# A change to a kernel

A Trainium2 kernel in raw Bass. Each change is traced through the code before it is run; then its result is given, and at the end why.

## The inputs

From the reference program:

~~~python
kernel_name = 'mk_macaron_d1_jaxref_r8_6d3c77'
~~~

The reference program's inputs, by name, type and shape:

~~~text
L0_attn_x: float32 [16, 256, 128]
L0_attn_ln_w: float32 [128]
L0_attn_ln_b: float32 [128]
L0_attn_w_q: float32 [128, 128]
L0_attn_w_kv: float32 [128, 256]
L0_attn_w_o: float32 [128, 128]
L0_attn_theta: float32 []
L0_ffn_router_w: float32 [64, 128]
L0_ffn_correction_bias: float32 [64]
L0_ffn_up_w: float32 [64, 128, 64]
L0_ffn_down_w: float32 [64, 64, 128]
L0_ffn_shared_up_w: float32 [128, 256]
L0_ffn_shared_down_w: float32 [256, 128]
~~~

## The kernel

This version passes the check below. Parts that the changes do not touch are left out, as marked.

~~~python
from contextlib import ExitStack
import concourse.bass as bass
import numpy as np
from concourse import mybir
F32 = mybir.dt.float32
F32R = mybir.dt.float32r
I32 = mybir.dt.int32
ALU = mybir.AluOpType
ACT = mybir.ActivationFunctionType
AX_X = mybir.AxisListType.X
P = 128
D = 128
TOKENS = 4096
TILE = 512
SUB = TILE // P
TILES = TOKENS // TILE
E = 64
I_MOE = 64
G = 8
GE = E // G
TOPK_GROUP = 4
SCALE = 2.5
I_SHARED = 256
RC = E * I_MOE // P
ROWS = P // E
SC = I_SHARED // P
NC = RC + SC
LAG = 5
BY_VECTOR = (3, 10)
BY_POOL = tuple(c for c in range(NC) if c not in BY_VECTOR)
PIECES = [(0, 8), (8, 16), (16, 24), (24, NC)]
EPS = 1e-5
T = 256
BATCHES = TOKENS // T
BS = T // P
HEADS = 16
HD = 8
ND = 5
NF = ND + 1
VW = D + HEADS
EXT = 12
NEG = -3.0e38
TWO_PI = 6.283185307179586
TWO_PI_PARTS = (6.28125, 0.0019350051879882812, 3.0199159819567e-07)
ROUND = 12582912.0
PI_BELOW = 3.1415925
def bc(ap, axis, shape):
    return ap.unsqueeze(axis).to_broadcast(shape)
class Own:
    def __init__(self, eng, sem):
        self.eng, self.sem, self.n = eng, sem, 0
    def done(self, instruction):
        self.n += 1
        instruction.then_inc(self.sem, 1)
        self.eng.wait_ge(self.sem, self.n)
    def clear(self):
        if self.n:
            self.eng.sem_clear(self.sem)
            self.n = 0
class Step:
    def __init__(self, h, u):
        self.h, self.u, self.n = h, u, 2 * h + u
    def next(self):
        return Step(self.h, 1) if self.u == 0 else Step(self.h + 1, 0)
    def prev(self):
        return Step(self.h, 0) if self.u == 1 else Step(self.h - 1, 1)
def wait(eng, sem, value):
    if not isinstance(value, int) or value > 0:
        eng.wait_ge(sem, value)
def rsqrt_estimate(v, own, y, a):
    own.done(v.tensor_scalar(y.bitcast(I32), a.bitcast(I32), -0.5, float(0x5F3759DF), ALU.mult, ALU.add))
def rsqrt_newton(v, own, y, tmp, a):
    own.done(v.tensor_tensor(tmp, y, y, ALU.mult))
    own.done(v.scalar_tensor_tensor(out=tmp, in0=tmp, scalar=-0.5, in1=a, op0=ALU.mult, op1=ALU.mult))
    own.done(v.scalar_tensor_tensor(out=y, in0=tmp, scalar=1.5, in1=y, op0=ALU.add, op1=ALU.mult))
def build(nc, x, ln_w, ln_b, w_q, w_qs, w_k, w_ks, w_v, w_o, theta, router_wT, bias, up_w, down_w,
          s_up, s_down, ident_in, lower_in, shift_in, mask_in, pos_in, base_in, sign_in, out):
    x1 = nc.dram_tensor("x_after_ffn1", (TOKENS, D), F32).ap()
    x2 = nc.dram_tensor("x_after_attn", (TOKENS, D), F32).ap()
    with ExitStack() as ctx:
        def sb(name, shape, dt=F32):
            return ctx.enter_context(nc.sbuf_tensor(name, shape, dt))
        def sem(name):
            return ctx.enter_context(nc.semaphore(name))
        banks = ctx.enter_context(nc.psum_tensor("banks", [P, 8, 512], F32))
        bank = [banks[:, i] for i in range(8)]
        up_hi = sb("up_hi", [P, NC, P], F32R)
        up_lo = sb("up_lo", [P, NC, P], F32R)
        down_hi = sb("down_hi", [P, NC, P], F32R)
        down_lo = sb("down_lo", [P, NC, P], F32R)
        up_raw = sb("up_raw", [P, NC, P])
        down_raw = sb("down_raw", [P, NC, P])
        rw = sb("rw", [P, E])
        biasB = sb("biasB", [P, E])
        ident = sb("ident", [P, P])
        lower = sb("lower", [P, G, G])
        wq = sb("wq", [P, 2, D])
        wkv = sb("wkv", [P, 3, D])
        wo = sb("wo", [P, D])
        lnw = sb("lnw", [P, 1])
        lnb = sb("lnb", [P, 1])
        shift = sb("shift", [P, ND - 1, P], F32R)
        mask = sb("mask", [P, NF, VW])
        ones = sb("ones", [P, P])
        th = sb("th", [P, 8])
        xt = sb("xt", [P, 2, SUB, D])
        xo = sb("xo", [P, 2, SUB, D])
        stats = sb("stats", [P, SUB, 6])
        mv = sb("mv", [P, SUB, 2])
        small = sb("small", [P, 8, SUB])
        xn = sb("xn", [P, SUB, D])
        xTf = sb("xTf", [P, TILE])
        xT_hi = sb("xT_hi", [P, 2, TILE], F32R)
        xT_lo = sb("xT_lo", [P, 2, TILE], F32R)
        root = sb("root", [P, 2, TILE])
        scores = sb("scores", [P, SUB, E])
        sfc = sb("sfc", [P, SUB * G, GE])
        hi1 = sb("hi1", [P, SUB * G, 4])
        lo1 = sb("lo1", [P, SUB * G, 4])
        hi2 = sb("hi2", [P, SUB * G, 2])
        lo2 = sb("lo2", [P, SUB * G, 2])
        mn = sb("mn", [P, SUB * G, 2])
        gsc = sb("gsc", [P, SUB, G])
        cmpb = sb("cmpb", [P, SUB, G, G])
        gmask = sb("gmask", [P, SUB * G])
        top8 = sb("top8", [P, SUB, 8])
        rest = sb("rest", [P, SUB, E])
        cmpa, comb = rest[:].rearrange("p s (g e) -> p s g e", e=G), rest
        guess = sb("guess", [P, SUB, E])
        tmp_c = sb("tmp_c", [P, SUB, E])
        cc = sb("cc", [P, SUB, E, ROWS])
        NH, NR, NG, NP = 4, 4, 4, 6
        work = sb("work", [P, (NR + NG) * TILE])
        cuts = [work[:, k * TILE:(k + 1) * TILE] for k in range(NR + NG)]
        r, g = cuts[0:NR], cuts[NR:]
        g_hi = sb("g_hi", [P, NP, TILE], F32R)
        g_lo = sb("g_lo", [P, NP, TILE], F32R)
        acc = xn[:].rearrange("p s d -> p (s d)")
        tabs = sb("tabs", [P, 4, T])
        tab_k = tabs[:, 0:2].rearrange("p s (w d) -> p s w d", w=2)
        tab_q = tabs[:, 2:4]
        trig = sb("trig", [P, 4, 2, T])
        warm = sb("warm", [P, 1])
        th_hi = sb("th_hi", [P, 1], F32R)
        def room(raw, shapes):
            flat, at, views = raw, 0, []
            for names, dims in shapes:
                n = int(np.prod(list(dims.values())))
                views.append(flat[:, at:at + n].rearrange(f"p ({names}) -> p {names}", **dims))
                at += n
            return views
        pair = ("u s d", dict(u=2, s=BS, d=D))
        xa, xr, xs, hn, hT, q_parts, qr, k_parts = room(down_raw[:].rearrange("p c d -> p (c d)"), [
            pair, pair, pair, pair, ("u t", dict(u=2, t=T)), ("w t", dict(w=2, t=T)), ("u t", dict(u=2, t=T)),
            ("s w d", dict(s=BS, w=2, d=D))])
        qf, at, atT = room(up_raw[:].rearrange("p c d -> p (c d)"), [("u f t", dict(u=2, f=NF, t=T)), pair, ("u t", dict(u=2, t=T))])
        a_stats = sb("a_stats", [P, BS, 6])
        a_mv = sb("a_mv", [P, BS, 2])
        a_small = sb("a_small", [P, 8, BS])
        k_ext = sb("k_ext", [P, BS, HEADS, EXT])
        kf, va_odd = room(work, [("u s f d", dict(u=2, s=BS, f=NF, d=D)), ("s w", dict(s=BS, w=VW))])
        va = [sb("va_even", [P, BS, VW])[:], va_odd]
        q_hi, q_lo = g_hi[:, 0:2, 0:T], g_hi[:, 2:4, 0:T]
        total = sb("total", [P, BS, VW])
        rmat, sums = room(trig[:].rearrange("p k a t -> p (k a t)"), [
            ("u f w", dict(u=2, f=NF, w=VW)), ("u w", dict(u=2, w=VW))])
        shift_raw = sb("shift_raw", [P, ND - 1, P])
        rz = sb("rz", [P, BS, HEADS])
        load_of = {n: sem(f"load_{n}") for n in
                   ["early", "table", "attn"] + [f"up{k}" for k in range(len(PIECES))] +
                   [f"down{k}" for k in range(len(PIECES))]}
        halved = sem("halved")
        up_hi_ready = sem("up_hi_ready")
        up_lo_ready = sem("up_lo_ready")
        down_hi_ready = sem("down_hi_ready")
        down_lo_ready = sem("down_lo_ready")
        ones_ready = sem("ones_ready")
        dve_own = sem("dve_own")
        def ffn_sems(tag):
            names = ["x_in0", "x_in1", "xn", "xTp", "xTf", "xsplit", "logits", "sig", "comb", "ccT", "root", "up",
                     "relu", "g", "g_hi", "g_lo", "g_lov", "down", "acc", "outT", "res_in0", "res_in1", "xo",
                     "stored0", "stored1"]
            return {n: sem(f"{tag}_{n}") for n in names}
        S1 = ffn_sems("f1")
        S2 = ffn_sems("f2")
        A = {n: sem(f"at_{n}") for n in
             ["x_in0", "x_in1", "xr_in0", "xr_in1", "hn", "hTp", "hT", "qp", "kvp", "v", "q_read", "k_read",
              "qrot", "k_ext", "k_lin", "sq", "kf", "shift_a", "shift_b", "qf_a", "qf_b", "state", "sums", "rmat", "out_read", "q_hi", "q_lo",
              "outp", "at", "atTp", "atT", "yp", "xo", "stored0", "stored1"]}
        trig_ready = sem("trig_ready")
        sin_ready = sem("sin_ready")
        shift_ready = sem("shift_ready")
        ACC = [bank[1], bank[7]]
        XT = bank[0]
        LG = bank[2]
        CT = bank[2]
        H = [bank[3], bank[4], bank[5], bank[6]]
        FIRST, LAST = Step(0, 0), Step(TILES // 2 - 1, 1)
        def load_x(sp, S, src, t):
            wait(sp, S["xn"], t.n - 1)
            sp.dma_start(xt[:, t.u], src_tile(src, t)).then_inc(S[f"x_in{t.u}"], 16)
        def load_residual(sp, S, src, t):
            sp.wait_ge(S[f"stored{t.u}"], 16 * (t.h + 1))
            sp.dma_start(xo[:, t.u], src_tile(src, t)).then_inc(S[f"res_in{t.u}"], 16)
        def src_tile(ap, t):
            return ap.rearrange("(n p) d -> p n d", p=P)[:, bass.ds(t.n * SUB, SUB), :]
        def store_x(sp, S, dst, t):
            sp.wait_ge(S["xo"], t.n + 1)
            sp.dma_start(src_tile(dst, t), xo[:, t.u]).then_inc(S[f"stored{t.u}"], 16)
        def sp_ffn_tile(sp, S, src, dst, t, first, last):
            if not last:
                load_x(sp, S, src, t.next())
            load_residual(sp, S, src, t)
            if not first:
                store_x(sp, S, dst, t.prev())
            if last and S is S1:
                sp.wait_ge(S1["stored0"], 16 * 2)
                sp_load_a(sp, Step(0, 0))
                sp_load_a(sp, Step(0, 1))
        def dve_norm(dve, S, t, own, part):
            ve = nc.vector
# ... lines 222 to 238 left out
            if part == 4:
                wait(dve, S["xTp"], t.n)
                for s in range(SUB):
                    i = ve.tensor_scalar(xn[:, s], xt[:, t.u, s], mv[:, s, 0:1], small[:, 1, s:s + 1],
                                         ALU.subtract, ALU.mult)
                i.then_inc(S["xn"], 1)
        def dve_split_x(dve, S, t, own, part):
            ve = nc.vector
            if part == 0:
                dve.wait_ge(S["xTf"], t.n + 1)
                wait(dve, S["up"], (t.n - 1) * NC)
                own.done(ve.tensor_copy(xT_hi[:, t.u], xTf[:]))
            if part == 1:
                ve.tensor_tensor(xT_lo[:, t.u], xTf[:], xT_hi[:, t.u].bitcast(F32), ALU.subtract)\
                    .then_inc(S["xsplit"], 1)
        def dve_route(dve, S, t, own, part):
# ... lines 255 to 259 left out
            if part == 1:
                ve.tensor_tensor(hi1[:], sfc[:, :, 0:4], sfc[:, :, 4:8], ALU.max)
                own.done(ve.tensor_tensor(lo1[:], sfc[:, :, 0:4], sfc[:, :, 4:8], ALU.min))
                ve.tensor_tensor(hi2[:], hi1[:, :, 0:2], hi1[:, :, 2:4], ALU.max)
                ve.tensor_tensor(mn[:], hi1[:, :, 0:2], hi1[:, :, 2:4], ALU.min)
                own.done(ve.tensor_tensor(lo2[:], lo1[:, :, 0:2], lo1[:, :, 2:4], ALU.max))
            if part == 2:
                own.done(ve.tensor_tensor(lo2[:], lo2[:], mn[:], ALU.max))
                ve.tensor_tensor(hi1[:, :, 0:1], hi2[:, :, 0:1], hi2[:, :, 1:2], ALU.max)
                ve.tensor_tensor(mn[:, :, 0:1], hi2[:, :, 0:1], hi2[:, :, 1:2], ALU.min)
                own.done(ve.tensor_tensor(lo1[:, :, 0:1], lo2[:, :, 0:1], lo2[:, :, 1:2], ALU.max))
                own.done(ve.tensor_tensor(lo1[:, :, 0:1], lo1[:, :, 0:1], mn[:, :, 0:1], ALU.max))
# ... lines 272 to 296 left out
                                                 op0=ALU.is_lt, op1=ALU.mult))
                own.done(ve.tensor_reduce(out=small[:, 3], in_=comb[:], axis=AX_X, op=ALU.add))
            if part == 10:
                own.done(ve.tensor_scalar(small[:, 3], small[:, 3], 1e-20, None, ALU.add))
                own.done(ve.reciprocal(small[:, 4], small[:, 3]))
                own.done(ve.tensor_scalar(small[:, 4], small[:, 4], 0.5 * SCALE, None, ALU.mult))
                own.done(ve.tensor_tensor(comb[:], comb[:], bc(small[:, 4], 2, [P, SUB, E]), ALU.mult))
            if part == 11:
                rsqrt_estimate(ve, own, guess[:], comb[:])
                own.done(ve.tensor_tensor(tmp_c[:], comb[:], guess[:], ALU.mult))
            if part == 12:
                own.done(ve.scalar_tensor_tensor(out=tmp_c[:], in0=tmp_c[:], scalar=-0.5, in1=guess[:],
                                                 op0=ALU.mult, op1=ALU.mult))
                own.done(ve.scalar_tensor_tensor(out=guess[:], in0=tmp_c[:], scalar=1.5, in1=guess[:],
                                                 op0=ALU.add, op1=ALU.mult))
            if part == 13:
                own.done(ve.tensor_tensor(tmp_c[:], comb[:], guess[:], ALU.mult))
                own.done(ve.tensor_tensor(tmp_c[:], tmp_c[:], guess[:], ALU.mult))
            if part == 14:
                own.done(ve.scalar_tensor_tensor(out=tmp_c[:], in0=tmp_c[:], scalar=-10.0 / 3.0, in1=tmp_c[:],
                                                 op0=ALU.add, op1=ALU.mult))
                own.done(ve.scalar_tensor_tensor(out=guess[:], in0=tmp_c[:], scalar=5.0, in1=guess[:],
                                                 op0=ALU.add, op1=ALU.mult))
            if part == 15:
                wait(dve, S["ccT"], t.n)
                twice = lambda ap: bc(ap, 3, [P, SUB, E, ROWS])
                ve.scalar_tensor_tensor(out=cc[:], in0=twice(comb[:]), scalar=0.375, in1=twice(guess[:]),
                                        op0=ALU.mult, op1=ALU.mult).then_inc(S["comb"], 1)
        def dve_residual(dve, S, t):
            dve.wait_ge(S["outT"], t.n + 1)
            dve.wait_ge(S[f"res_in{t.u}"], 16 * (t.h + 1))
            x_out = xo[:, t.u].rearrange("p s d -> p (s d)")
            nc.vector.tensor_tensor(x_out, XT, x_out, ALU.add).then_inc(S["xo"], 1)
        def buf(t, c, count):
            return (t.u * NC + c) % count
        def earlier(t, c, count):
            return (t, c - count) if c >= count else (t.prev(), c - count + NC)
        def parts_free(eng, S, t, c):
            t, c = (t, c - NP) if c >= NP else (t.prev(), max(k for k in range(NC) if k % NP == c % NP))
            wait(eng, S["down"], t.n * NC + c + 1)
        def low_made(t, c):
            name, chunks = ("g_lov", BY_VECTOR) if c in BY_VECTOR else ("g_lo", BY_POOL)
            return name, t.n * len(chunks) + chunks.index(c) + 1
        def take_low(eng, engine, S, t, c):
            n = t.n * NC + c
            eng.wait_ge(S["g_hi"], n + 1)
            parts_free(eng, S, t, c)
            b = c % NP
            engine.tensor_tensor(g_lo[:, b], g[buf(t, c, NG)], g_hi[:, b].bitcast(F32), ALU.subtract)\
                .then_inc(S[low_made(t, c)[0]], 1)
        def dve_relu(dve, S, t, c):
            n = t.n * NC + c
            if c == 0:
                dve.wait_ge(S["root"], t.n + 1)
            dve.wait_ge(S["up"], n + 1)
            wait(dve, S["g_hi"], n + 1 - NR)
            if c < RC:
                i = nc.vector.scalar_tensor_tensor(out=r[buf(t, c, NR)], in0=H[buf(t, c, NH)], scalar=0.0,
                                                   in1=root[:, t.u], op0=ALU.max, op1=ALU.mult)
            else:
                i = nc.vector.tensor_scalar(r[buf(t, c, NR)], H[buf(t, c, NH)], 0.0, None, ALU.max)
            i.then_inc(S["relu"], 1)
        NORM_AT = (1, 2, 3, 4, 9)
        SPLIT_AT = (13, 14)
        ROUTE_AT = (16, 17, 18, 19, 20, 21, 22, 23, 24, 25, 26, 27, 28, 29, 30, 31)
        def dve_ffn_tile(dve, S, t, first, last, own):
            for c in range(NC):
                dve_relu(dve, S, t, c)
                if c - 2 in BY_VECTOR:
                    take_low(dve, nc.vector, S, t, c - 2)
                if first and S is S1:
                    dve_trig_part(dve, c, own)
                if last and S is S1 and 11 <= c < 16:
                    dve_a_norm(dve, Step(0, 0), own, c - 11)
                if last and S is S1 and 17 <= c < 22:
                    dve_a_norm(dve, Step(0, 1), own, c - 17)
                if last and S is S1 and 24 <= c < 27:
                    dve_a_rotate(dve, FIRST, own, c - 24)
                if c == 8 and not first:
                    dve_residual(dve, S, t.prev())
                if last:
                    continue
                if c in NORM_AT:
                    dve_norm(dve, S, t.next(), own, NORM_AT.index(c))
                if c in SPLIT_AT:
                    dve_split_x(dve, S, t.next(), own, SPLIT_AT.index(c))
                if c in ROUTE_AT:
                    dve_route(dve, S, t.next(), own, ROUTE_AT.index(c))
            own.clear()
        def dve_parts(part_of, parts, dve, S, t, own):
            for part in parts:
                part_of(dve, S, t, own, part)
        def act_xTf(act, S, t):
            act.wait_ge(S["xTp"], t.n + 1)
            wait(act, S["logits"], t.n)
            wait(act, S["xsplit"], t.n)
            nc.scalar.activation(xTf[:], XT, ACT.Copy).then_inc(S["xTf"], 1)
        def act_sigmoid(act, S, t):
            act.wait_ge(S["logits"], t.n + 1)
            wait(act, S["comb"], t.n)
            nc.scalar.activation(scores[:].rearrange("p s e -> p (s e)"), LG[:, 0:SUB * E],
                                 ACT.Sigmoid).then_inc(S["sig"], 1)
        def act_root(act, S, t):
            act.wait_ge(S["ccT"], t.n + 1)
            wait(act, S["relu"], (t.n - 1) * NC)
            nc.scalar.activation(root[:, t.u], CT, ACT.Copy).then_inc(S["root"], 1)
        def act_acc(act, S, t):
            act.wait_ge(S["down"], (t.n + 1) * NC)
            nc.scalar.activation(acc, ACC[t.u], ACT.Copy).then_inc(S["acc"], 1)
        def act_square(act, S, t, c):
            n = t.n * NC + c
            act.wait_ge(S["relu"], n + 1)
            made, count = low_made(*earlier(t, c, NG))
            wait(act, S[made], count)
            nc.scalar.activation(g[buf(t, c, NG)], r[buf(t, c, NR)], ACT.Square).then_inc(S["g"], 1)
            parts_free(act, S, t, c)
            nc.scalar.activation(g_hi[:, c % NP], r[buf(t, c, NR)], ACT.Square).then_inc(S["g_hi"], 1)
        def act_ffn_tile(act, S, t, first, last):
            for c in range(NC):
                act_square(act, S, t, c)
                if first and S is S1:
                    act_setup_part(act, c)
                if c == LAG and not first:
                    act_acc(act, S, t.prev())
                if last:
                    if S is S1 and c == 21:
                        act.wait_ge(load_of["attn"], 16 * 10)
                        act_a_hT(act, FIRST)
                    continue
                if c == 12:
                    act_xTf(act, S, t.next())
                if c == 15:
                    act_sigmoid(act, S, t.next())
                if c == 33:
                    act_root(act, S, t.next())
        def pool_ffn_tile(pool, S, t, first):
            for c in range(NC):
                if c in BY_POOL:
                    take_low(pool, nc.gpsimd, S, t, c)
                if first and S is S1 and c in (4, 10):
                    pool_low(pool, down_raw, down_hi, down_lo, down_hi_ready, down_lo_ready, (c + 8) // 6)
        def pe_transpose_x(pe, S, t):
            pe.wait_ge(S["xn"], t.n + 1)
            wait(pe, S["xo"], t.n - 1)
            for s in range(SUB):
                i = nc.tensor.transpose(XT[:, s * P:(s + 1) * P], xn[:, s], ident[:])
            i.then_inc(S["xTp"], 1)
        def pe_router(pe, S, t):
            pe.wait_ge(S["xTf"], t.n + 1)
            wait(pe, S["root"], t.n)
            for s in range(SUB):
                i = nc.tensor.matmul(LG[:, s * E:(s + 1) * E], xTf[:, s * P:(s + 1) * P], rw[:],
                                     start=True, stop=True)
            i.then_inc(S["logits"], 1)
        def pe_transpose_c(pe, S, t):
            pe.wait_ge(S["comb"], t.n + 1)
            wait(pe, S["sig"], t.n + 1)
            for s in range(SUB):
                i = nc.tensor.transpose(CT[:, s * P:(s + 1) * P],
                                        cc[:, s].rearrange("p e r -> p (e r)"), ident[:])
            i.then_inc(S["ccT"], 1)
        def pe_transpose_out(pe, S, t):
            pe.wait_ge(S["acc"], t.n + 2)
            wait(pe, S["xTf"], t.n + 1)
            for s in range(SUB):
                i = nc.tensor.transpose(XT[:, s * P:(s + 1) * P], acc[:, s * P:(s + 1) * P], ident[:])
            i.then_inc(S["outT"], 1)
        def pe_down(pe, S, t, c):
            n = t.n * NC + c
            made, count = low_made(t, c)
            pe.wait_ge(S[made], count)
            if c == 0:
                wait(pe, S["acc"], t.n)
            if isinstance(t.n, int) and t.n == 0 and S is S1 and c in starts:
                pe.wait_ge(down_lo_ready, 1 + starts.index(c))
            b = c % NP
            nc.tensor.matmul(ACC[t.u], down_hi[:, c], g_hi[:, b], start=(c == 0), stop=False)
            nc.tensor.matmul(ACC[t.u], down_hi[:, c], g_lo[:, b], start=False, stop=False)
            nc.tensor.matmul(ACC[t.u], down_lo[:, c], g_hi[:, b], start=False, stop=(c == NC - 1))\
                .then_inc(S["down"], 1)
        starts = [a for a, _ in PIECES]
        def pe_ffn_tile(pe, S, t, first, last):
            for c in range(NC):
                n = t.n * NC + c
                if c == 0:
                    pe.wait_ge(S["xsplit"], t.n + 1)
                wait(pe, S["relu"], n + 1 - NH)
                if first and S is S1 and c in starts:
                    pe.wait_ge(up_lo_ready, 1 + starts.index(c))
                h = H[buf(t, c, NH)]
                nc.tensor.matmul(h, up_hi[:, c], xT_hi[:, t.u], start=True, stop=False)
                nc.tensor.matmul(h, up_hi[:, c], xT_lo[:, t.u], start=False, stop=False)
                nc.tensor.matmul(h, up_lo[:, c], xT_hi[:, t.u], start=False, stop=True).then_inc(S["up"], 1)
                if c >= LAG:
                    pe_down(pe, S, t, c - LAG)
                elif not first:
                    pe_down(pe, S, t.prev(), NC - LAG + c)
                if c == 8 and not first:
                    pe_transpose_out(pe, S, t.prev())
                if last:
                    if S is S1 and c == 20:
                        pe.wait_ge(S1["xo"], TILES - 1)
                        pe_a_hT(pe, FIRST)
                    if S is S1 and c == 23:
                        pe.wait_ge(S1["acc"], TILES)
                        pe.wait_ge(S1["root"], TILES)
                        pe.wait_ge(load_of["attn"], 16 * 10)
                        pe_a_qkv(pe, FIRST)
                    continue
                if c == 12:
                    pe_transpose_x(pe, S, t.next())
                if c == 14:
                    pe_router(pe, S, t.next())
                if c == 33:
                    pe_transpose_c(pe, S, t.next())
        def ffn_tiles(eng, step):
            step(FIRST, True, False)
            with eng.Fori(0, (TILES - 2) // 2) as it:
                step(Step(it, 1), False, False)
                step(Step(it + 1, 0), False, False)
            step(LAST, False, True)
        def sp_ffn(sp, S, src, dst):
            ffn_tiles(sp, lambda t, first, last: sp_ffn_tile(sp, S, src, dst, t, first, last))
            store_x(sp, S, dst, LAST)
        def act_ffn(act, S):
            act.sem_inc(S["acc"], 1)
            ffn_tiles(act, lambda t, first, last: act_ffn_tile(act, S, t, first, last))
        def dve_ffn(dve, S, own):
            ffn_tiles(dve, lambda t, first, last: dve_ffn_tile(dve, S, t, first, last, own))
        def pool_ffn(pool, S):
            ffn_tiles(pool, lambda t, first, last: pool_ffn_tile(pool, S, t, first))
        def pe_ffn_end(pe, S):
            for c in range(NC - LAG, NC):
                pe_down(pe, S, LAST, c)
            pe_transpose_out(pe, S, LAST)
        AT = banks[:, 3, 0:T]
        T0 = banks[:, 0, 0:T]
        Q = banks[:, 0].rearrange("p (w t) -> p w t", w=2)
        KV = banks[:, 1:3]
        Y = AT.rearrange("p (s d) -> p s d", s=BS)
        ST = banks[:, 4:6, 0:NF // 2 * (D + 1)].rearrange("p b (f w) -> p b f w", w=D + 1)
        QS = banks[:, 6].rearrange("p (w t) -> p w t", w=2)
        OUT = banks[:, 7, 0:BS * VW].rearrange("p (s w) -> p s w", s=BS)
        SUMS = banks[:, 7, BS * VW:(BS + 1) * VW]
        def tokens_of(ap, t):
            return ap.rearrange("(n p) d -> p n d", p=P)[:, bass.ds(t.n * BS, BS), :]
        def sp_load_a(sp, t):
            wait(sp, A["hn"], t.n - 1)
            sp.dma_start(xa[:, t.u], tokens_of(x1, t)).then_inc(A[f"x_in{t.u}"], 16)
        def sp_load_r(sp, t):
            wait(sp, A["xo"], t.n - 1)
            sp.dma_start(xr[:, t.u], tokens_of(x1, t)).then_inc(A[f"xr_in{t.u}"], 16)
        def sp_store(sp, t):
            sp.wait_ge(A["xo"], t.n + 1)
            sp.dma_start(tokens_of(x2, t), xs[:, t.u]).then_inc(A[f"stored{t.u}"], 16)
        def dve_a_norm(dve, t, own, part):
            ve = nc.vector
            var, both, rstd, tmp = a_mv[:, :, 1], a_small[:, 0], a_small[:, 1], a_small[:, 3]
            if part == 0:
                dve.wait_ge(A[f"x_in{t.u}"], 16 * (t.h + 1))
                for s in range(BS):
                    i = ve.bn_stats(out=a_stats[:, s], in_=xa[:, t.u, s])
                own.done(i)
                for s in range(BS):
                    i = ve.bn_aggr(out=a_mv[:, s], in_=a_stats[:, s])
                own.done(i)
            if part == 1:
                own.done(ve.tensor_scalar(tmp, var, EPS, EPS, ALU.add, ALU.mult))
                own.done(ve.tensor_tensor(both, tmp, var, ALU.add))
                rsqrt_estimate(ve, own, rstd, both)
            if part == 2:
                rsqrt_newton(ve, own, rstd, tmp, both)
                rsqrt_newton(ve, own, rstd, tmp, both)
            if part == 3:
                rsqrt_newton(ve, own, rstd, tmp, both)
            if part == 4:
                wait(dve, A["hTp"], t.n - 1)
                for s in range(BS):
                    i = ve.tensor_scalar(hn[:, t.u, s], xa[:, t.u, s], a_mv[:, s, 0:1], a_small[:, 1, s:s + 1],
                                         ALU.subtract, ALU.mult)
                i.then_inc(A["hn"], 1)
        def dve_a_rotate(dve, t, own, part):
            ve = nc.vector
            if part == 0:
                dve.wait_ge(A["qp"], t.n + 1)
                ve.tensor_tensor(q_parts[:], Q, tab_q, ALU.mult).then_inc(A["q_read"], 1)
                dve.wait_ge(A["q_read"], t.n + 1)
                wait(dve, A["qf_b"], t.n - 1)
                wait(dve, A["sq"], t.n - 1)
                wait(dve, A["q_lo"], t.n - 1)
                ve.tensor_tensor(qr[:, t.u], q_parts[:, 0], q_parts[:, 1], ALU.add).then_inc(A["qrot"], 1)
            if part == 1:
                dve.wait_ge(A["kvp"], t.n + 1)
                ve.tensor_tensor(k_parts[:].rearrange("p s w d -> p s (w d)"), KV[:, :, 0:2 * D],
                                 tabs[:, 0:2], ALU.mult).then_inc(A["k_read"], 1)
            if part == 2:
                dve.wait_ge(A["k_read"], t.n + 1)
                wait(dve, A["k_lin"], t.n)
                wait(dve, A["kf"], t.n)
                heads = k_parts[:].rearrange("p s w (h e) -> p s w h e", e=HD)
                own.done(ve.tensor_tensor(k_ext[:, :, :, 0:HD], heads[:, :, 0], heads[:, :, 1], ALU.add))
                ve.tensor_copy(k_ext[:, :, :, HD:EXT], k_ext[:, :, :, 0:EXT - HD]).then_inc(A["k_ext"], 1)
        def act_a_values(act, t):
            act.wait_ge(A["kvp"], t.n + 1)
            act.wait_ge(A["k_read"], t.n + 1)
            wait(act, A["state"], t.n - 1)
            nc.scalar.activation(va[t.u][:, :, 0:D], KV[:, :, 2 * D:3 * D], ACT.Copy).then_inc(A["v"], 1)
        def act_a_q_high(act, t):
            act.wait_ge(A["qrot"], t.n + 1)
            wait(act, A["shift_b"], t.n - 1)
            nc.scalar.activation(q_hi[:, t.u], qr[:, t.u], ACT.Copy).then_inc(A["q_hi"], 1)
        def pool_a_q_low(pool, t):
            pool.wait_ge(A["q_hi"], t.n + 1)
            wait(pool, A["shift_b"], t.n - 1)
            nc.gpsimd.tensor_tensor(q_lo[:, t.u], qr[:, t.u], q_hi[:, t.u].bitcast(F32), ALU.subtract)\
                .then_inc(A["q_lo"], 1)
        def pool_a_key_features(pool, t):
            pool.wait_ge(A["k_ext"], t.n + 1)
            wait(pool, A["state"], t.n - 1)
            for d in range(1, ND):
                i = nc.gpsimd.tensor_tensor(kf[:, t.u, :, d].rearrange("p s (h e) -> p s h e", e=HD),
                                            k_ext[:, :, :, 0:HD], k_ext[:, :, :, d:d + HD], ALU.mult)
            i.then_inc(A["kf"], 1)
        def dve_a_query_features(dve, t, k):
            dve.wait_ge(A["shift_a" if k == 0 else "shift_b"], t.n + 1)
            if k == 0:
                wait(dve, A["outp"], t.n - 1)
            nc.vector.tensor_tensor(qf[:, t.u, 1 + 2 * k:3 + 2 * k], QS, bc(qr[:, t.u], 1, [P, 2, T]), ALU.mult)\
                .then_inc(A["qf_a" if k == 0 else "qf_b"], 1)
        def dve_a_state(dve, t):
            ve = nc.vector
            dve.wait_ge(A["state"], t.n + 1)
            wait(dve, A["outp"], t.n - 1)
            half = lambda ap: ap.rearrange("p (b f) w -> p b f w", b=2)
            ve.tensor_tensor(half(rmat[:, t.u, 0:NF, 0:D]), ST[:, :, :, 0:D], half(mask[:, :, 0:D]), ALU.mult)
            ve.tensor_tensor(half(rmat[:, t.u, 0:NF, D:VW]), ST[:, :, :, D:D + 1].to_broadcast([P, 2, NF // 2, HEADS]),
                             half(mask[:, :, D:VW]), ALU.mult).then_inc(A["rmat"], 1)
        def act_a_sums(act, t):
            act.wait_ge(A["state"], t.n + 1)
            wait(act, A["out_read"], t.n - 1)
            nc.scalar.activation(sums[:, t.u], SUMS, ACT.Copy).then_inc(A["sums"], 1)
        def dve_a_normalise(dve, t, own):
            ve = nc.vector
            dve.wait_ge(A["outp"], t.n + 1)
            dve.wait_ge(A["sums"], t.n + 1)
            ve.tensor_tensor(total[:], OUT, bc(sums[:, t.u], 1, [P, BS, VW]), ALU.add).then_inc(A["out_read"], 1)
            dve.wait_ge(A["out_read"], t.n + 1)
            own.done(ve.reciprocal(rz[:], total[:, :, D:VW]))
            wait(dve, A["atTp"], t.n - 1)
            heads = lambda ap: ap.rearrange("p s (h e) -> p s h e", e=HD)
            ve.tensor_tensor(heads(at[:, t.u]), heads(total[:, :, 0:D]), bc(rz[:], 3, [P, BS, HEADS, HD]), ALU.mult)\
                .then_inc(A["at"], 1)
        def dve_a_residual(dve, t):
            dve.wait_ge(A["yp"], t.n + 1)
            dve.wait_ge(A[f"xr_in{t.u}"], 16 * (t.h + 1))
            dve.wait_ge(A[f"stored{t.u}"], 16 * (t.h + 1))
            nc.vector.tensor_tensor(xs[:, t.u], Y, xr[:, t.u], ALU.add).then_inc(A["xo"], 1)
        def act_a_linear_q(act, t):
            act.wait_ge(A["qrot"], t.n + 1)
            wait(act, A["outp"], t.n - 1)
            nc.scalar.activation(qf[:, t.u, 0], qr[:, t.u], ACT.Square)
            nc.scalar.activation(qf[:, t.u, ND], qr[:, t.u], ACT.Copy).then_inc(A["sq"], 1)
        def act_a_keys(act, t):
            act.wait_ge(A["k_ext"], t.n + 1)
            wait(act, A["state"], t.n - 1)
            keys = k_ext[:, :, :, 0:HD]
            for f, func in ((0, ACT.Square), (ND, ACT.Copy)):
                i = nc.scalar.activation(kf[:, t.u, :, f].rearrange("p s (h e) -> p s h e", e=HD), keys, func)
            i.then_inc(A["k_lin"], 1)
        def act_a_hT(act, t):
            act.wait_ge(A["hTp"], t.n + 1)
            wait(act, A["kvp"], t.n - 1)
            nc.scalar.activation(hT[:, t.u], T0, ACT.Identity, bias=lnb[:], scale=lnw[:]).then_inc(A["hT"], 1)
        def act_a_atT(act, t):
            act.wait_ge(A["atTp"], t.n + 1)
            wait(act, A["yp"], t.n - 1)
            nc.scalar.activation(atT[:, t.u], AT, ACT.Copy).then_inc(A["atT"], 1)
        def pe_a_hT(pe, t):
            pe.wait_ge(A["hn"], t.n + 1)
            wait(pe, A["q_read"], t.n)
            for s in range(BS):
                i = nc.tensor.transpose(T0[:, s * P:(s + 1) * P], hn[:, t.u, s], ident[:])
            i.then_inc(A["hTp"], 1)
        def pe_a_qkv(pe, t):
            pe.wait_ge(A["hT"], t.n + 1)
            for w in range(2):
                i = nc.tensor.matmul(Q[:, w], wq[:, w], hT[:, t.u], start=True, stop=True)
            i.then_inc(A["qp"], 1)
            wait(pe, A["v"], t.n)
            for s in range(BS):
                i = nc.tensor.matmul(KV[:, s, 0:3 * D], hT[:, t.u, s * P:(s + 1) * P],
                                     wkv[:].rearrange("p w d -> p (w d)"), start=True, stop=True)
            i.then_inc(A["kvp"], 1)
        def pe_a_shift(pe, t, k):
            if k == 0:
                pe.wait_ge(A["q_lo"], t.n + 1)
                wait(pe, A["qf_b"], t.n)
            else:
                pe.wait_ge(A["qf_a"], t.n + 1)
            for w in range(2):
                nc.tensor.matmul(QS[:, w], shift[:, 2 * k + w], q_hi[:, t.u], start=True, stop=False)
                i = nc.tensor.matmul(QS[:, w], shift[:, 2 * k + w], q_lo[:, t.u], start=False, stop=True)
            i.then_inc(A["shift_a" if k == 0 else "shift_b"], 1)
        def pe_a_state(pe, t):
            pe.wait_ge(A["kf"], t.n + 1)
# ... lines 702 to 712 left out
        def pe_a_out(pe, t):
            pe.wait_ge(A["qf_b"], t.n + 1)
            pe.wait_ge(A["sq"], t.n + 1)
            pe.wait_ge(A["rmat"], t.n + 1)
            wait(pe, A["out_read"], t.n)
            wait(pe, A["sums"], min(BATCHES, t.n + 2) if isinstance(t.n, int) else t.n + 2)
            for s in range(BS):
                for f in range(NF):
                    i = nc.tensor.matmul(OUT[:, s], qf[:, t.u, f, s * P:(s + 1) * P], rmat[:, t.u, f],
                                     start=(f == 0), stop=(f == NF - 1))
            i.then_inc(A["outp"], 1)
        def pe_a_atT(pe, t):
            pe.wait_ge(A["at"], t.n + 1)
            wait(pe, A["atT"], t.n)
            wait(pe, A["xo"], t.n)
            for s in range(BS):
                i = nc.tensor.transpose(AT[:, s * P:(s + 1) * P], at[:, t.u, s], ident[:])
            i.then_inc(A["atTp"], 1)
        def pe_a_y(pe, t):
            pe.wait_ge(A["atT"], t.n + 1)
            for s in range(BS):
                i = nc.tensor.matmul(Y[:, s], atT[:, t.u, s * P:(s + 1) * P], wo[:], start=True, stop=True)
            i.then_inc(A["yp"], 1)
        STAGES = 5
        def stages(k, t):
            out = []
            for back in range(STAGES):
                busy = k is None or 0 <= k - back < BATCHES
                out.append(t if busy else None)
                t = t.prev()
            return out
        def sequences(eng, step):
            head = 6
            for k in range(head):
                step(stages(k, Step(k // 2, k % 2)), k)
            with eng.Fori(head // 2, BATCHES // 2) as it:
                step(stages(None, Step(it, 0)), None)
                step(stages(None, Step(it, 1)), None)
            for k in range(BATCHES, BATCHES + STAGES - 1):
                step(stages(k, Step(k // 2, k % 2)), k)
        def pe_a_step(pe, t, k):
            if t[2]:
                pe_a_shift(pe, t[2], 0)
            if t[1] and k != 1:
                pe_a_qkv(pe, t[1])
            if k == 17:
# ... lines 759 to 764 left out
            if t[3]:
                pe_a_out(pe, t[3])
            if t[0] and k != 0:
                pe_a_hT(pe, t[0])
            if k == 16:
                pe.wait_ge(A["q_read"], BATCHES)
                pe_transpose_x(pe, S2, FIRST)
            if k == 18:
                pe_transpose_c(pe, S2, FIRST)
            if t[4]:
                pe_a_y(pe, t[4])
        def dve_a_step(dve, t, k, own):
            if t[2]:
                dve_a_query_features(dve, t[2], 0)
            if t[1] and k != 1:
                for part in range(3):
                    dve_a_rotate(dve, t[1], own, part)
            if t[0] and k not in (0, 1):
                for part in range(5):
                    dve_a_norm(dve, t[0], own, part)
            if k == 16:
                dve_parts(dve_norm, range(len(NORM_AT)), dve, S2, FIRST, own)
            if k == 17:
                dve_parts(dve_split_x, range(len(SPLIT_AT)), dve, S2, FIRST, own)
                dve_parts(dve_route, range(0, 4), dve, S2, FIRST, own)
            if t[2]:
# ... lines 791 to 794 left out
            if k == 18:
                dve_parts(dve_route, range(9, len(ROUTE_AT)), dve, S2, FIRST, own)
            if t[3]:
                dve_a_normalise(dve, t[3], own)
# ... lines 799 to 801 left out
        def act_a_step(act, t, k):
# ... lines 803 to 812 left out
            if t[4]:
                act_a_atT(act, t[4])
            if t[0] and k != 0:
                act_a_hT(act, t[0])
            if k == 16:
                act_xTf(act, S2, FIRST)
            if k == 18:
                act_root(act, S2, FIRST)
        def pool_a_step(pool, t, k):
            if t[1]:
                pool_a_q_low(pool, t[1])
                pool_a_key_features(pool, t[1])
        def sp_a_step(sp, t, k):
            if k == 2:
                for u in range(2):
                    sp.wait_ge(S1[f"stored{u}"], 16 * (TILES // 2 + 1))
            if t[0] and k not in (0, 1):
                sp_load_a(sp, t[0])
            if k == 16:
# ... lines 832 to 838 left out
        def dve_trig_part(dve, c, own):
            ve = nc.vector
            q, rest1 = th[:, 1:2], th[:, 2:3]
            pos, base, sign, turns = (trig[:, k].rearrange("p a t -> p (a t)") for k in range(4))
            if c == 0:
                dve.wait_ge(load_of["table"], 16 * 4)
                own.done(ve.tensor_scalar(q, th[:, 0:1], 1.0 / 220.0, None, ALU.mult))
                own.done(ve.tensor_copy(th_hi[:], q))
                own.done(ve.tensor_tensor(th[:, 3:4], q, th_hi[:].bitcast(F32), ALU.subtract))
                own.done(ve.scalar_tensor_tensor(out=rest1, in0=th_hi[:].bitcast(F32), scalar=-220.0,
                                                 in1=th[:, 0:1], op0=ALU.mult, op1=ALU.add))
                own.done(ve.scalar_tensor_tensor(out=rest1, in0=th[:, 3:4], scalar=-220.0, in1=rest1,
                                                 op0=ALU.mult, op1=ALU.add))
                own.done(ve.scalar_tensor_tensor(out=q, in0=rest1, scalar=1.0 / 220.0, in1=q,
                                                 op0=ALU.mult, op1=ALU.add))
            if c == 1:
                own.done(ve.tensor_scalar(base, base, q, None, ALU.mult))
                own.done(ve.tensor_tensor(pos, pos, base, ALU.mult))
            if c == 2:
                own.done(ve.tensor_scalar(turns, pos, 1.0 / TWO_PI, ROUND, ALU.mult, ALU.add))
                own.done(ve.tensor_scalar(turns, turns, ROUND, None, ALU.subtract))
            if 3 <= c <= 5:
                own.done(ve.scalar_tensor_tensor(out=pos, in0=turns, scalar=-TWO_PI_PARTS[c - 3], in1=pos,
                                                 op0=ALU.mult, op1=ALU.add))
            if c == 6:
                ve.tensor_scalar(pos, pos, PI_BELOW, -PI_BELOW, ALU.min, ALU.max).then_inc(trig_ready, 1)
            if c == 9:
                dve.wait_ge(sin_ready, 1)
                own.done(ve.tensor_tensor(turns, turns, turns, ALU.mult))
                half, sg, sn = trig[:, 3], trig[:, 2], trig[:, 1]
                k_view = lambda ap: ap[:, 0].rearrange("p (s d) -> p s d", s=BS)
                ve.tensor_scalar(tab_k[:, :, 0], k_view(half), -2.0, 1.0, ALU.mult, ALU.add)
                ve.tensor_scalar(tab_q[:, 0], half[:, 1], -2.0, 1.0, ALU.mult, ALU.add)
                ve.tensor_tensor(tab_k[:, :, 1], k_view(sn), k_view(sg), ALU.mult)
                own.done(ve.tensor_tensor(tab_q[:, 1], sn[:, 1], sg[:, 1], ALU.mult))
        def act_high_part(act, raw, hi, loads, ready, k):
            a, b = PIECES[k]
            act.wait_ge(load_of[f"{loads}{k}"], 16 * (2 if k == len(PIECES) - 1 else 1))
            nc.scalar.activation(hi[:, a:b], raw[:, a:b], ACT.Copy).then_inc(ready, 1)
        def pool_low(pool, raw, hi, lo, hi_ready, ready, k):
            a, b = PIECES[k]
            pool.wait_ge(hi_ready, k + 1)
            nc.gpsimd.tensor_tensor(lo[:, a:b], raw[:, a:b], hi[:, a:b].bitcast(F32), ALU.subtract).then_inc(ready, 1)
        def act_setup_part(act, c):
            if c == 12:
                act.wait_ge(load_of["attn"], 16 * 10)
                nc.scalar.activation(shift[:], shift_raw[:], ACT.Copy).then_inc(shift_ready, 1)
            if c == 8:
                act.wait_ge(trig_ready, 1)
                nc.scalar.activation(trig[:, 1], trig[:, 0], ACT.Sin)
                nc.scalar.activation(trig[:, 3], trig[:, 0], ACT.Sin, scale=0.5).then_inc(sin_ready, 1)
        block = ctx.enter_context(nc.Block())
        def load_piece(eng, what, k, raw, routed, shared):
            a, b = PIECES[k]
            eng.dma_start(raw[:, a:min(b, RC)], routed[:, a:min(b, RC)]).then_inc(load_of[f"{what}{k}"], 16)
            if b == NC:
                eng.dma_start(raw[:, RC:NC], shared).then_inc(load_of[f"{what}{k}"], 16)
        @block.sync
        def _(sp):
# ... lines 898 to 917 left out
            for u in range(2):
                sp.wait_ge(S2[f"stored{u}"], 16 * (TILES // 2 + 1))
        @block.scalar
        def _(act):
# ... lines 922 to 925 left out
            nc.scalar.activation(warm[:], ones[:, 0:1], ACT.Sigmoid)
            act_xTf(act, S1, FIRST)
            act_high_part(act, up_raw, up_hi, "up", up_hi_ready, 0)
            act_sigmoid(act, S1, FIRST)
            for k in (1, 2, 3):
                act_high_part(act, up_raw, up_hi, "up", up_hi_ready, k)
            for k in range(len(PIECES)):
                if k == len(PIECES) - 1:
                    act.wait_ge(load_of[f"down{k}"], 16 * 2)
                    nc.scalar.activation(down_raw[:, RC:NC], down_raw[:, RC:NC], ACT.Copy, scale=0.5)\
                        .then_inc(halved, 1)
                    act.wait_ge(halved, 1)
# ... lines 938 to 946 left out
        def _(pool):
            nc.gpsimd.memset(va[0][:, :, D:VW], 1.0)
            nc.gpsimd.memset(ones[:], 1.0).then_inc(ones_ready, 1)
            for k in range(len(PIECES)):
                pool_low(pool, up_raw, up_hi, up_lo, up_hi_ready, up_lo_ready, k)
            for k in (0, 1):
                pool_low(pool, down_raw, down_hi, down_lo, down_hi_ready, down_lo_ready, k)
            pool_ffn(pool, S1)
            pool.wait_ge(S1["down"], TILES * NC)
            nc.gpsimd.memset(va[1][:, :, D:VW], 1.0).then_inc(ones_ready, 1)
            sequences(pool, lambda t, k: pool_a_step(pool, t, k))
            pool_ffn(pool, S2)
        @block.vector
        def _(dve):
            own = Own(dve, dve_own)
            dve_parts(dve_norm, range(len(NORM_AT)), dve, S1, FIRST, own)
            dve_parts(dve_split_x, range(len(SPLIT_AT)), dve, S1, FIRST, own)
            dve.wait_ge(load_of["early"], 16 * 4)
            dve_parts(dve_route, range(len(ROUTE_AT)), dve, S1, FIRST, own)
            own.clear()
            dve_ffn(dve, S1, own)
# ... lines 968 to 974 left out
        def _(pe):
            pe.wait_ge(load_of["early"], 16 * 4)
            pe_transpose_x(pe, S1, FIRST)
            pe_router(pe, S1, FIRST)
            pe_transpose_c(pe, S1, FIRST)
            ffn_tiles(pe, lambda t, first, last: pe_ffn_tile(pe, S1, t, first, last))
            pe.wait_ge(load_of["attn"], 16 * 10)
            pe.wait_ge(A["q_read"], 1)
            pe.wait_ge(shift_ready, 1)
            pe_ffn_end(pe, S1)
            pe.wait_ge(S1["xo"], TILES)
            pe.wait_ge(ones_ready, 2)
            sequences(pe, lambda t, k: pe_a_step(pe, t, k))
            pe.wait_ge(A["xo"], BATCHES)
            ffn_tiles(pe, lambda t, first, last: pe_ffn_tile(pe, S2, t, first, last))
            pe_ffn_end(pe, S2)
def constants():
# ... lines 992 to 1013 left out
def rope_base():
    return np.array([0.0, 0.3517848551273346, 1.3223326206207275, 4.000000953674316], np.float32)
def kernel(**inputs):
# ... lines 1017 to 1041 left out
    args = [nc.dram_tensor(n, a.shape, mybir.dt.from_np(a.dtype), kind="ExternalInput").ap() for n, a in arrays.items()]
    args.append(nc.dram_tensor("out", (TOKENS, D), F32, kind="ExternalOutput").ap())
# ... lines 1044 to 1047 left out
~~~

## The check

Each version is built for the chip and then run in the instruction-level simulator with its race detector on. The run must end, and the outputs must be finite and agree with the reference within bounds. A version can fail by a data race, a semaphore race, a deadlock, NaN or inf, wrong values, a read of memory that it has not written, or a refusal by the build. The simulator fills memory that was never written with NaN and refuses most reads of bytes that still belong to an earlier tile.

## Change 1, to the kernel above

~~~diff
--- before.py
+++ after.py
@@ -26,7 +26,7 @@
 SC = I_SHARED // P
 NC = RC + SC
 LAG = 5
-BY_VECTOR = (3, 10)
+BY_VECTOR = (8,)
 BY_POOL = tuple(c for c in range(NC) if c not in BY_VECTOR)
 PIECES = [(0, 8), (8, 16), (16, 24), (24, NC)]
 EPS = 1e-5
@@ -135,7 +135,7 @@
         r, g = cuts[0:NR], cuts[NR:]
         g_hi = sb("g_hi", [P, NP, TILE], F32R)
         g_lo = sb("g_lo", [P, NP, TILE], F32R)
-        acc = xn[:].rearrange("p s d -> p (s d)")
+        acc = sb("acc", [P, TILE])
         tabs = sb("tabs", [P, 4, T])
         tab_k = tabs[:, 0:2].rearrange("p s (w d) -> p s w d", w=2)
         tab_q = tabs[:, 2:4]
@@ -356,9 +356,9 @@
             else:
                 i = nc.vector.tensor_scalar(r[buf(t, c, NR)], H[buf(t, c, NH)], 0.0, None, ALU.max)
             i.then_inc(S["relu"], 1)
-        NORM_AT = (1, 2, 3, 4, 9)
-        SPLIT_AT = (13, 14)
-        ROUTE_AT = (16, 17, 18, 19, 20, 21, 22, 23, 24, 25, 26, 27, 28, 29, 30, 31)
+        NORM_AT = (0, 1, 2, 4, 5)
+        SPLIT_AT = (10, 12)
+        ROUTE_AT = (14, 15, 16, 17, 18, 19, 20, 21, 22, 23, 24, 25, 26, 27, 28, 29)
         def dve_ffn_tile(dve, S, t, first, last, own):
             for c in range(NC):
                 dve_relu(dve, S, t, c)
@@ -366,13 +366,13 @@
                     take_low(dve, nc.vector, S, t, c - 2)
                 if first and S is S1:
                     dve_trig_part(dve, c, own)
-                if last and S is S1 and 11 <= c < 16:
-                    dve_a_norm(dve, Step(0, 0), own, c - 11)
-                if last and S is S1 and 17 <= c < 22:
-                    dve_a_norm(dve, Step(0, 1), own, c - 17)
+                if last and S is S1 and 13 <= c < 18:
+                    dve_a_norm(dve, Step(0, 0), own, c - 13)
+                if last and S is S1 and 18 <= c < 23:
+                    dve_a_norm(dve, Step(0, 1), own, c - 18)
                 if last and S is S1 and 24 <= c < 27:
                     dve_a_rotate(dve, FIRST, own, c - 24)
-                if c == 8 and not first:
+                if c == 11 and not first:
                     dve_residual(dve, S, t.prev())
                 if last:
                     continue
@@ -402,7 +402,7 @@
             nc.scalar.activation(root[:, t.u], CT, ACT.Copy).then_inc(S["root"], 1)
         def act_acc(act, S, t):
             act.wait_ge(S["down"], (t.n + 1) * NC)
-            nc.scalar.activation(acc, ACC[t.u], ACT.Copy).then_inc(S["acc"], 1)
+            nc.scalar.activation(acc[:], ACC[t.u], ACT.Copy).then_inc(S["acc"], 1)
         def act_square(act, S, t, c):
             n = t.n * NC + c
             act.wait_ge(S["relu"], n + 1)
@@ -423,9 +423,9 @@
                         act.wait_ge(load_of["attn"], 16 * 10)
                         act_a_hT(act, FIRST)
                     continue
+                if c == 8:
+                    act_xTf(act, S, t.next())
                 if c == 12:
-                    act_xTf(act, S, t.next())
-                if c == 15:
                     act_sigmoid(act, S, t.next())
                 if c == 33:
                     act_root(act, S, t.next())
@@ -437,7 +437,7 @@
                     pool_low(pool, down_raw, down_hi, down_lo, down_hi_ready, down_lo_ready, (c + 8) // 6)
         def pe_transpose_x(pe, S, t):
             pe.wait_ge(S["xn"], t.n + 1)
-            wait(pe, S["xo"], t.n - 1)
+            wait(pe, S["xo"], t.n - 2)
             for s in range(SUB):
                 i = nc.tensor.transpose(XT[:, s * P:(s + 1) * P], xn[:, s], ident[:])
             i.then_inc(S["xTp"], 1)
@@ -457,7 +457,7 @@
             i.then_inc(S["ccT"], 1)
         def pe_transpose_out(pe, S, t):
             pe.wait_ge(S["acc"], t.n + 2)
-            wait(pe, S["xTf"], t.n + 1)
+            wait(pe, S["xTf"], min(TILES, t.n + 3) if isinstance(t.n, int) else t.n + 3)
             for s in range(SUB):
                 i = nc.tensor.transpose(XT[:, s * P:(s + 1) * P], acc[:, s * P:(s + 1) * P], ident[:])
             i.then_inc(S["outT"], 1)
@@ -491,7 +491,7 @@
                     pe_down(pe, S, t, c - LAG)
                 elif not first:
                     pe_down(pe, S, t.prev(), NC - LAG + c)
-                if c == 8 and not first:
+                if c == 11 and not first:
                     pe_transpose_out(pe, S, t.prev())
                 if last:
                     if S is S1 and c == 20:
@@ -503,9 +503,9 @@
                         pe.wait_ge(load_of["attn"], 16 * 10)
                         pe_a_qkv(pe, FIRST)
                     continue
+                if c == 8:
+                    pe_transpose_x(pe, S, t.next())
                 if c == 12:
-                    pe_transpose_x(pe, S, t.next())
-                if c == 14:
                     pe_router(pe, S, t.next())
                 if c == 33:
                     pe_transpose_c(pe, S, t.next())
~~~

### Trace

1. The hunks, in order.
 - `BY_VECTOR = (8,)` makes `BY_POOL` 33 chunks of NC = 34; it touches `g_lov`, `g_lo` and their counts.
 - `acc` becomes its own `[P, TILE]` buffer in place of a view of `xn`.
 - `NORM_AT`, `SPLIT_AT` and `ROUTE_AT` move earlier; they still have 5, 2 and 16 entries.
 - In S1's last tile, `dve_a_norm` moves to c = 13..17 and 18..22. `dve_residual` moves from c = 8 to 11.
 - `act_acc` writes `acc[:]`.
 - `act_xTf` moves from c = 12 to 8, and `act_sigmoid` from 15 to 12.
 - `pe_transpose_x` waits `xo` at t.n - 2 and moves from c = 12 to 8.
 - `pe_transpose_out` waits `xTf` at t.n + 3 (capped at 8 for ints) and moves from c = 8 to 11. `pe_router` moves from 14 to 12.

2. Does the new buffer fit? Bytes per partition:
 - six weight tensors of 17408: 104448
 - `rw` through `th`: 10408
 - `xt` through `cc`: 35200
 - `work`, `g_hi`, `g_lo`: 40960
 - `tabs`, `trig`, `warm`, `th_hi`: 12296
 - `a_stats` through `rz`, with `k_ext`, `va_even`, `total`, `shift_raw`: 6144

 That is 209456, and `acc` adds 2048, giving 211504. Rounding the odd small tensors up to 32 bytes adds 144. The Trainium skill (SBUF) gives about 208 KiB usable, about 212,800, so about 1,200 bytes remain. It fits, narrowly.

3. Are the low-part counts right? `low_made` for chunk 8 gives `g_lov`, t.n + 1. For chunk 33 it gives `g_lo`, 33·t.n + 33. For FIRST, `earlier` at c = 3 names chunk 33 of tile -1: -33 + 33 = 0, so the wait is skipped. At c = 4 it is chunk 0, count 1. `g` slots: chunk 8 is overwritten by `act_square` at c = 12, which waits `g_lov`; DVE makes it at c = 10. `g_lo` slot 2: chunk 8 waits through `parts_free` for down of chunk 2, and chunk 14 on Pool waits for down of chunk 8. All 34 chunks have exactly one maker, since `pool_ffn_tile` tests `c in BY_POOL`.

4. Can bank 0 (`XT`) be overwritten before it is read? In tile n, PE now issues transpose_x(n+1) at c = 8, then transpose_out(n-1) at c = 11.
 - transpose_x(n+1) waits `xo` >= n-1, so residual(n-2) has read. Residual(n-1) reads data that is not yet written, so it needs no wait here.
 - Was `xTf`(n) read before x(n+1) is written? PE already waited `xTf` >= n+1 in router(n). Tile 0: router(0) waited 1.
 - transpose_out(n-1) waits (n-1)+3 = n+2, so ACT has read x(n+1).
 - Residual(n-1) waits `outT` >= n; x(n+2) in the next tile waits `xo` >= n.

 Values: tile 1 waits 2·it = 0 in the loop, which is trivially met and correct, since no residual preceded. Tile 4: x(5) waits 3; out(3) waits `xTf` 6. Tile 6: out(5) waits 8, the total that exists. Tile 7: out(6) is capped at min(8, 9) = 8. `pe_ffn_end`: min(8, 10) = 8. No wait exceeds the supply.

5. Does the new order close a cycle in a middle tile n?
 - DVE norm part 4 at c = 5 waits only `xTp` >= n+1, from tile n-1.
 - PE c = 8 needs relu through chunk 4, low of chunk 3 and `xn` n+2: all earlier on DVE and Pool.
 - ACT c = 8 squares chunk 8, then waits `xTp` n+2 from PE c = 8; its `logits` and `xsplit` waits, n+1, were met in tile n-1.
 - DVE c = 10 takes low of chunk 8 (`g_hi` from ACT c = 8, before the xTf), then split part 0 waits `xTf` n+2.
 - PE c = 11 needs relu through chunk 7, low of chunk 6, `acc` (ACT c = 5) and `xTf` from ACT c = 8.
 - DVE c = 11 waits up of chunk 11, issued before that transpose, then `outT`.
 - PE c = 12 router needs `xTf` and `root` >= n+1 (ACT c = 33 of tile n-1). ACT sigmoid at c = 12 waits it; its square needs relu(12) and low(8).
 - DVE route from c = 14 finds `sig`. The first route part and parts 3 to 9 are partly left out; their order is unchanged.
 - Route part 15 at c = 29 raises `comb` before PE's c = 33.

 Every edge points to an earlier place.

6. Are the loads early enough for norm at c = 0? SP in tile n-1 ends with store(n-2), waiting residual(n-2) at DVE c = 11 of tile n-1. Then load_x(n+1) waits `xn` >= n, raised long before. DVE at c = 0 of tile n only waits. The residual's `res_in` load is issued before the following store, so SP cannot hold it up. The first tile's load_x(1) waits on `xn` at 0, which is skipped.

7. Tile 0 extras: `act_setup_part` at c = 8 waits `trig_ready` (DVE c = 6); DVE c = 9 waits `sin_ready`, issued ahead of the ACT xTf. ACT c = 12 waits for loads only. Pool's `pool_low` at c = 4 and 10 is independent of `BY_VECTOR`.

8. Hazards on `acc` and `xn`. act_acc(n-1) overwrites `acc` after `down` >= n·NC. That last down is issued on PE after transpose_out(n-2), and the Trainium skill (TensorE) states that matmuls complete in program order, so the read is over. Transpose_out(n-1) waits `acc` >= n+1, correct with the initial increment of 1. `xn` for n+1 is written after `xTp` >= n+1, x(n)'s reads. With the alias gone, the earlier norm cannot destroy `acc`.

9. Hazards on `xTf`, `xT_hi`, `xT_lo`: ACT overwrites `xTf` after router(n) and split(n). DVE overwrites slot u after `up` >= n·NC, tile n-1's matmuls. Part 1 follows the completed part 0 through `own.done`. All closed.

10. S1's last tile. Could DVE c = 13 hang on `x_in0`? SP stores tile 6 after residual(6) at DVE c = 11, then loads both batches. No later DVE work is needed. PE c = 20 waits `xo` >= 7 (c = 11) and `hn` >= 1 (c = 17). DVE relu(21) needs PE c = 21, which follows. Step(0,1) part 0 at c = 18 rewrites `a_stats`, whose last read at c = 13 had its own wait, and `a_mv`, which part 4 at c = 17 reads, with an own wait before `a_mv`. ACT c = 21 reads hT; PE c = 23 then feeds DVE c = 24, as before.

11. S2's first tile: `xo` at -2 is skipped, where the old -1 was also skipped. The parts of `pe_a_step` and `dve_a_step` left out are not altered.

12. Nothing found fails. The riskiest access is transpose_x(n+1) into bank 0 before residual(n-1) has run; `wait(pe, S["xo"], t.n - 2)` together with the `xTf` wait at t.n + 3 closes it. The tight space sum is the remaining doubt. The forecast is a pass.

Verdict before the run: it passes the check (chance of passing: 88 in 100).

### Result

The version passed the check.

## Why change 1 passed

A near version deadlocked:

~~~text
DeadlockException: Deadlock detected!
simulate(): machine quiescent with 13 timeline(s) still parked — deadlock:
  Core 0: ACT waits for DVE, DVE waits for PE, PE waits for ACT.
  The program has branches, so an instruction said to be still to come may never run.
  Core 0: ACT is stuck at I-662 (RegisterAlu, just before kernel.py:411): f1_relu (Sem130) is 43 and must be >= 44. DVE I-4271 (TensorScalarPtr, kernel.py:354) adds 1 on each pass of its loop, and DVE is stuck in that loop at I-4364; 101 more instructions would add to it.
[cut]
~~~

From that version to this one:

~~~diff
--- before.py
+++ after.py
@@ -358,6 +358,6 @@
             i.then_inc(S["relu"], 1)
         NORM_AT = (0, 1, 2, 4, 5)
-        SPLIT_AT = (13, 14)
-        ROUTE_AT = (16, 17, 18, 19, 20, 21, 22, 23, 24, 25, 26, 27, 28, 29, 30, 31)
+        SPLIT_AT = (10, 12)
+        ROUTE_AT = (14, 15, 16, 17, 18, 19, 20, 21, 22, 23, 24, 25, 26, 27, 28, 29)
         def dve_ffn_tile(dve, S, t, first, last, own):
             for c in range(NC):
@@ -367,11 +367,11 @@
                 if first and S is S1:
                     dve_trig_part(dve, c, own)
-                if last and S is S1 and 11 <= c < 16:
-                    dve_a_norm(dve, Step(0, 0), own, c - 11)
-                if last and S is S1 and 17 <= c < 22:
-                    dve_a_norm(dve, Step(0, 1), own, c - 17)
+                if last and S is S1 and 13 <= c < 18:
+                    dve_a_norm(dve, Step(0, 0), own, c - 13)
+                if last and S is S1 and 18 <= c < 23:
+                    dve_a_norm(dve, Step(0, 1), own, c - 18)
                 if last and S is S1 and 24 <= c < 27:
                     dve_a_rotate(dve, FIRST, own, c - 24)
-                if c == 8 and not first:
+                if c == 11 and not first:
                     dve_residual(dve, S, t.prev())
                 if last:
@@ -424,7 +424,7 @@
                         act_a_hT(act, FIRST)
                     continue
-                if c == 11:
+                if c == 8:
                     act_xTf(act, S, t.next())
-                if c == 15:
+                if c == 12:
                     act_sigmoid(act, S, t.next())
                 if c == 33:
@@ -492,5 +492,5 @@
                 elif not first:
                     pe_down(pe, S, t.prev(), NC - LAG + c)
-                if c == 8 and not first:
+                if c == 11 and not first:
                     pe_transpose_out(pe, S, t.prev())
                 if last:
@@ -504,7 +504,7 @@
                         pe_a_qkv(pe, FIRST)
                     continue
-                if c == 11:
+                if c == 8:
                     pe_transpose_x(pe, S, t.next())
-                if c == 14:
+                if c == 12:
                     pe_router(pe, S, t.next())
                 if c == 33:
~~~

The easiest break is the new order on bank 0. `pe_transpose_out` now waits `xTf` at `t.n + 3`. When PE issues it in tile n for tile n-1, it needs `xTf` >= n+2, the copy of x(n+1). PE must therefore have issued `pe_transpose_x` for n+1 first, and ACT must reach `act_xTf` without needing that output. Here PE does x at c = 8 and out at c = 11, ACT copies at c = 8, and DVE waits for `outT` only at c = 11. By then relu through chunk 11 is issued, so ACT's c = 8 is not held.

The near version had transpose_out at c = 8, but transpose_x and `act_xTf` at c = 11. In tile 1, PE at c = 8 would wait `xTf` >= 3 with 2 given. DVE finishes relu of chunk 8 (34 + 9 = 43), then at c = 8 enters `dve_residual` and waits `outT`. ACT at c = 9 needs relu 44. The message prints that: `f1_relu` is 43 and must reach 44, with ACT on DVE, DVE on PE, PE on ACT. Its printed part does not name the DVE and PE waits; the code and the count fix those two.

The deciding rule comes from the code: each engine runs its waits in program order, so a wait ahead of the work that feeds it never ends. The pass is the simulator's; a chip run is not run.

The trace in hindsight. Steps 4 and 5 decided it: x(n+1) at c = 8 before out(n-1) at c = 11, with `xTf` coming from ACT c = 8. Step 12 ranked the bank 0 overwrite as riskiest; the near run shows the wait cycle was the nearer danger.

One loose wording and one false one. Step 7, "ACT c = 12 waits for loads only": that holds for `act_setup_part`; ACT at c = 12 also waits `relu`, the low-part count and, in `act_sigmoid`, `logits`. Step 10, "ACT c = 21 reads hT": `act_a_hT` reads `T0` and writes `hT`. Neither changes the result.

The space sum recounts to 211504 bytes, and the pass settles that doubt for the build. Step 5 leaned on left-out parts of `dve_norm` and `dve_route`.

To carry over. When a wait on a shared PSUM bank is raised to a later tile's count and the two writers swap order, check on each engine's program order that the feeding transpose and copy come before that wait, and that no third engine's wait on its result blocks the copy.
